# A change to a kernel

A Trainium2 kernel in raw Bass for eight cores. Each change is traced through the code before it is run; then its result is given, and at the end why.

## The inputs

From the reference program:

~~~python
kernel_name = 'mk_seq_preln_d1_jaxref_2048_1e8b78'
def setup_inputs(seed: int = 0):
    np.random.seed(seed)
    _w = jnp.asarray
    def _L0_attn_setup():
        import jax, jax.numpy as jnp
        import numpy as np
        B, S, D, H, DK, DL, DR = (2, 2048, 2048, 16, 128, 512, 64)
        EPS = 1e-06
        def _rmsnorm(x, w):
            return x * jax.lax.rsqrt(jnp.mean(x * x, axis=-1, keepdims=True) + EPS) * w
        def _rope_tables(seq_len, d):
            quarter = d // 4
            freq = (1.0 / 10000.0) ** jnp.linspace(0.0, 1.0, quarter, dtype=jnp.float32)
            freq = jnp.concatenate([freq, jnp.zeros((quarter,), jnp.float32)])
            theta = jnp.arange(seq_len, dtype=jnp.float32)[:, None] * freq[None, :]
            return (jnp.cos(theta), jnp.sin(theta))
        def _apply_rope(x, cos, sin):
            half = x.shape[-1] // 2
            x1, x2 = (x[..., :half], x[..., half:])
            c = cos[None, None, :, :]
            s = sin[None, None, :, :]
            y1 = x1 * c + x2 * s
            y2 = -x1 * s + x2 * c
            return jnp.concatenate([y1, y2], axis=-1)
        key = jax.random.key(seed)
        ks = jax.random.split(key, 9)
        w = lambda k, sh: jax.random.normal(k, sh, jnp.float32) * 0.02
        return {'x': jax.random.normal(ks[0], (B, S, D), jnp.float32), 'wq': w(ks[1], (D, H * DK)), 'w_kv_down': w(ks[2], (D, DL)), 'w_k_rope': w(ks[3], (DL, H * DR)), 'w_k_nope': w(ks[4], (DL, H * (DK - DR))), 'wv': w(ks[5], (DL, H * DK)), 'wo': w(ks[6], (H * DK, D)), 'q_norm_w': jnp.ones((DK,), jnp.float32), 'k_norm_w': jnp.ones((DK,), jnp.float32)}
    _L0_attn_in = _L0_attn_setup()
    def _L0_ffn_setup():
        import jax, jax.numpy as jnp
        import numpy as np
        D_MODEL = 2048
        D_FF = 8192
        BATCH = 4
        SEQ = 2048
        MAX_EXP = 4
        NUM_BITS = 8
        C_CHUNKS = 2
        SCALE = 0.1
        def _pow2_ternary(key, out_dim, in_dim, max_exp):
            k1, k2 = jax.random.split(key)
            t = jax.random.randint(k1, (out_dim, in_dim), -1, 2).astype(jnp.float32)
            e = jax.random.randint(k2, (out_dim, in_dim), 0, max_exp + 1).astype(jnp.float32)
            return t * jnp.exp2(-e)
        def _lookup_act(h):
            total_bits = NUM_BITS * C_CHUNKS
            qmax = 2 ** (total_bits - 1) - 1
            qmin = -2 ** (total_bits - 1)
            q = jnp.clip(jnp.round(h / SCALE), qmin, qmax)
            return jax.nn.gelu(q * SCALE)
        key = jax.random.key(seed)
        kx, k1, k2 = jax.random.split(key, 3)
        x = jax.random.normal(kx, (BATCH, SEQ, D_MODEL), dtype=jnp.float32)
        W1 = _pow2_ternary(k1, D_FF, D_MODEL, MAX_EXP)
        W2 = _pow2_ternary(k2, D_MODEL, D_FF, MAX_EXP)
        return {'x': x, 'W1': W1, 'W2': W2}
    _L0_ffn_in = _L0_ffn_setup()
    _d = {
        "L0_attn_x": _L0_attn_in["x"],
        "L0_attn_wq": _L0_attn_in["wq"],
        "L0_attn_w_kv_down": _L0_attn_in["w_kv_down"],
        "L0_attn_w_k_rope": _L0_attn_in["w_k_rope"],
        "L0_attn_w_k_nope": _L0_attn_in["w_k_nope"],
        "L0_attn_wv": _L0_attn_in["wv"],
        "L0_attn_wo": _L0_attn_in["wo"],
        "L0_attn_q_norm_w": _L0_attn_in["q_norm_w"],
        "L0_attn_k_norm_w": _L0_attn_in["k_norm_w"],
        "L0_ffn_W1": _L0_ffn_in["W1"],
        "L0_ffn_W2": _L0_ffn_in["W2"],
    }
    _x0 = _d["L0_attn_x"]
    _d["L0_attn_x"] = jax.random.normal(jax.random.fold_in(jax.random.key(seed), 1), (8, 2048, 2048), dtype=_x0.dtype)
    del _x0
    return _d
~~~

## The kernel

This version passes the check below. Parts that the changes do not touch are left out, as marked.

~~~python
import contextlib
import numpy as np
import concourse.bass as bass
import concourse.mybir as mybir
from concourse.alu_op_type import AluOpType as OP
from concourse.bass_utils import run_bass_kernel_spmd
F32 = mybir.dt.float32
BF16 = mybir.dt.bfloat16
AF = mybir.ActivationFunctionType
AX = mybir.AxisListType.X
S, D, H, DK, DL, DFF = 2048, 2048, 16, 128, 512, 8192
M32 = float(np.float32(1.5 * 2 ** 23))
M64 = float(1.5 * 2 ** 52)
PI_LO = float(np.nextafter(np.float32(np.pi), np.float32(0.0)))
INV_2PI = float(np.float32(1.0 / (2.0 * np.pi)))
C2PI_HI = 6.28125
C2PI_LO = float(2.0 * np.pi - 6.28125)
EXP_ROOM = 75.0
LAST = 639
PERM = list(range(0, 16)) + list(range(32, 48)) + list(range(16, 32)) + list(range(48, 128))
FREQ = [float(f) for f in
        np.float32(1.0 / 10000.0) ** np.linspace(0.0, 1.0, 16, dtype=np.float32)]
BASE = 16512
# ... lines 24 to 26 left out
MISC = R34 + 65536
def steps():
    out = []
    for g in range(4):
        for qb in range(4):
            for hh in range(4):
                for kt in range(4 * qb + 4):
                    out.append((g, qb, hh, kt))
    return out
STEPS = steps()
UNIT_END = [n for n, (g, qb, hh, kt) in enumerate(STEPS) if kt == 4 * qb + 3]
def unit_of(n):
    g, qb, hh, kt = STEPS[n]
    return g * 16 + qb * 4 + hh
def diag_of(n):
    g, qb, hh, kt = STEPS[n]
    return kt - 4 * qb
DIAG_UPTO = [sum(1 for m in range(n + 1) if diag_of(m) >= 0) for n in range(640)]
def kb_of(i):
    if i < 4:
        return -27 + 5 * i
    if i < 8:
        return -5 + 5 * (i - 4)
    if i < 16:
        return 15 + 8 * (i - 8)
    return 80 + 9 * (i - 16)
KB = {kb_of(i): i for i in range(64)}
K_SQ, K_V, K_RED, K_RS, K_NORM, K_TR = 1, 3, 4, 5, 8, 11
IT0 = -28
QKV0 = 57
TSEQ = sorted([(kb_of(i) + K_TR, 0, i) for i in range(64)] +
              [(UNIT_END[u] + 6, 1, u) for u in range(64)])
TIDX = {(kind, i): e for e, (it, kind, i) in enumerate(TSEQ)}
TAT = {}
for _e, (_it, _kind, _i) in enumerate(TSEQ):
    TAT.setdefault(_it, []).append((_kind, _i))
QSEQ = [(r // 4, 4 * tb + r % 4) for tb in range(4) for r in range(8)] + \
       [(g, tc) for g in (2, 3) for tc in range(16)]
QEND = [max(n for n in range(64) if QSEQ[n][0] == g) for g in range(4)]
LN_TR = {3: 4, 5: 5, 6: 6, 7: 7, 9: 8, 11: 9, 13: 10, 15: 11, 17: 12, 19: 13, 21: 14, 23: 15}
LN_PREP = {0: 4, 2: 5, 3: 6, 5: 7, 6: 8, 8: 9, 10: 10, 12: 11, 14: 12, 16: 13, 18: 14, 20: 15}
NPRE, NRING = 4, 12
def w_index(tb, part, k):
    return tb * 128 + part * 64 + k
def a_pos(fc):
    if fc < 16:
        return 32 + fc
    if fc < 48:
        return fc - 16
    return fc
def build_nc():
    nc = bass.Bass("TRN2", target_bir_lowering=False)
    def din(name, shape):
        return nc.dram_tensor(name, shape, F32, kind="ExternalInput").ap()
    x_h = din("x", [S, D])
    wkv_h = din("wkvp", [128, 16, 512])
# ... lines 83 to 88 left out
    qw_h = din("qw", [DK, 1])
    kw_h = din("kw", [DK, 1])
    qwr_h = din("qwr", [1, DK])
    kwr_h = din("kwr", [1, DK])
    out_h = nc.dram_tensor("out", [S, D], F32, kind="ExternalOutput").ap()
    w1b_h = nc.dram_tensor("w1b", [64, 128, 2048], BF16, kind="Internal").ap()
    w2b_h = nc.dram_tensor("w2b", [64, 128, 2048], BF16, kind="Internal").ap()
    x2_h = nc.dram_tensor("x2s", [S, D], F32, kind="Internal").ap()
    def sb(name, shape, dt, off):
        return nc.alloc_sbuf_tensor_at(name, [128] + shape, dt, offset=off).ap()
# ... lines 99 to 112 left out
    ln1T = sb("ln1T", [16, 16, 128], BF16, R1)
# ... lines 114 to 119 left out
    latT = sb("latT", [4, 2048], BF16, R34)
    wkv = sb("wkv", [16, 512], BF16, R34 + 16384)
    wk = sb("wk", [4, 2048], BF16, R34 + 16384)
    wq = [sb("wq0", [16, 512], BF16, R34 + 32768), sb("wq1", [16, 512], BF16, R34 + 49152)]
# ... lines 124 to 132 left out
    Z = MISC + 2560
# ... lines 134 to 136 left out
    qn = [sb(f"qn{i}", [4, 128], BF16, Z + 4096 + 1024 * i) for i in range(2)]
    avt = [sb(f"avt{i}", [4, 128], BF16, Z + 4096 + 1024 * i) for i in range(2)]
    rt1 = sb("rt1", [4, 2, 16], F32, Z + 6144)
    rt2 = sb("rt2", [4, 2, 16], F32, Z + 6656)
    ktoka = [sb(f"ktoka{i}", [4, 128], BF16, Z + 7168 + 1024 * i) for i in range(2)]
    ktokb = [sb(f"ktokb{i}", [4, 128], BF16, R34 + 49152 + 1024 * i) for i in range(4)]
    ktok = [ktoka[i % 2] if i < 5 else ktokb[i % 4] for i in range(64)]
    KFREE = [None if i < 2 or 5 <= i < 9 else i - 2 if i < 5 else i - 4 for i in range(64)]
    ksq = sb("ksq", [4, 128], F32, Z + 9216)
    t1 = [sb(f"t1{i}", [512], F32, Z + 2048 * i) for i in range(2)]
    t2 = [sb(f"t2{i}", [512], F32, Z + 4096 + 2048 * i) for i in range(2)]
    V0 = Z + 11264
    sqj = sb("sqj", [4, 128], BF16, V0 + 1056)
# ... lines 150 to 160 left out
    kwc = sb("kwc", [1], F32, V0 + 800)
    qwc = sb("qwc", [1], F32, V0 + 832)
# ... lines 163 to 168 left out
    qwb = sb("qwb", [128], F32, R2 + 12288)
    kwb = sb("kwb", [128], F32, R2 + 12800)
    qkm = sb("qkm", [2], F32, R2 + 13312)
    bnd = sb("bnd", [1], F32, R2 + 13344)
    def view(ap, off, dims):
        return bass.AP(ap.tensor, ap.offset + off, [[ap.ap[0][0], 128]] + dims)
    with contextlib.ExitStack() as stk:
        bank = [stk.enter_context(nc.psum_tensor(f"b{i}", [128, 512], F32))[:, :]
                for i in range(8)]
        bankh = [b.bitcast(BF16) for b in bank]
        def sem(name):
            return stk.enter_context(nc.semaphore(name))
        def sems(name, n):
            return [stk.enter_context(nc.semaphore(f"{name}{i}")) for i in range(n)]
        d_sm = sem("d_sm")
        d_xa = sems("d_xa", 3)
        d_kv = sem("d_kv")
        d_wq = sems("d_wq", 4)
# ... lines 187 to 207 left out
        s_ln = sem("s_ln")
        s_lT = sem("s_lT")
        s_lE = sem("s_lE")
        s_m2 = sem("s_m2")
        s_r2 = sem("s_r2")
        s_n2 = sem("s_n2")
        s_a2 = sem("s_a2")
# ... lines 215 to 217 left out
        s_latE = sem("s_latE")
        s_Q = sem("s_Q")
        s_qss = sem("s_qss")
        s_qsd = sem("s_qsd")
        s_qn = sem("s_qn")
        s_qro = sem("s_qro")
        s_qT = sem("s_qT")
        s_qE = sem("s_qE")
# ... lines 226 to 248 left out
        s_f2E = sem("s_f2E")
        def sync_prog(sy):
            sy.dma_start(out=xa[0], in_=x_h[0:128, :]).then_inc(d_xa[0], 16)
            sy.dma_start(out=qwc, in_=qw_h).then_inc(d_sm, 16)
            sy.dma_start(out=kwc, in_=kw_h).then_inc(d_sm, 16)
            sy.dma_start(out=qwb, in_=bass.AP(qwr_h.tensor, 0, [[0, 128], [1, 128]])
                         ).then_inc(d_sm, 16)
            sy.dma_start(out=kwb, in_=bass.AP(kwr_h.tensor, 0, [[0, 128], [1, 128]])
                         ).then_inc(d_sm, 16)
            for c in range(1, 16):
                if c >= 3:
                    sy.wait_ge(s_ln, c - 2)
                sy.dma_start(out=xa[c % 3], in_=x_h[c * 128:(c + 1) * 128, :]
                             ).then_inc(d_xa[c % 3], 16)
            sy.wait_ge(s_av, 480)
            for c in range(3):
                sy.dma_start(out=xd[c], in_=x_h[c * 128:(c + 1) * 128, :]).then_inc(d_xd[c], 16)
            sy.wait_ge(d_c[0], 128)
            sy.wait_ge(s_av, 640)
            for w in range(NPRE):
                sy.dma_start(out=wpre[w], in_=w1b_h[w]).then_inc(d_wp[w], 16)
            for c in range(16):
                sy.wait_ge(s_woE, 4 * c + 4)
                sy.dma_start(out=x2_h[c * 128:(c + 1) * 128, :], in_=xd[c % 3]
                             ).then_inc(d_xs[c % 3], 16)
                if c + 3 < 16:
                    sy.wait_ge(s_a2, c + 1)
                    sy.wait_ge(d_xs[c % 3], 16 * (c // 3 + 1))
                    sy.dma_start(out=xd[c % 3], in_=x_h[(c + 3) * 128:(c + 4) * 128, :]
                                 ).then_inc(d_xd[c % 3], 16)
            for c in range(3):
                sy.wait_ge(d_xs[c], 16 * len(range(c, 16, 3)))
            sy.wait_ge(s_wo, 64)
            for w in range(NPRE, 512):
                tb, part, k = w // 128, w % 128 // 64, w % 64
                r = w - NPRE
                if tb == 0 and k % 8 == 0:
                    sy.wait_ge(d_c[part * 8 + k // 8], 128)
                if r >= NRING:
                    sy.wait_ge(s_w, w - NRING + 1)
                if part == 1 and k % 16 == 4:
                    dq = k // 16
                    for tcl in range(4):
                        m = (tb * 4 + dq) * 4 + tcl
                        if m >= 8:
                            sy.wait_ge(d_o[m % 8], 16 * (m // 8))
                        row = (tb * 4 + tcl) * 128
                        sy.dma_start(out=xr[m % 8],
                                     in_=x2_h[row:row + 128, dq * 512:(dq + 1) * 512]
                                     ).then_inc(d_xr[m % 8], 16)
                src = (w1b_h if part == 0 else w2b_h)[k]
                sy.dma_start(out=wr[r % NRING], in_=src).then_inc(d_w[r % NRING], 16)
            for i in range(8):
                sy.wait_ge(d_o[i], 16 * 8)
        def gpsimd_prog(g):
            def load_cast(out, in_, sm):
                g.dma_start(out=out, in_=in_, max_dma_last_dim=8192).then_inc(sm, 16)
            def cast_batch(b):
                if b >= 3:
                    g.wait_ge(d_c[b - 3], 128)
                src, dst, k0 = (w1_h, w1b_h, 8 * b) if b < 8 else (w2_h, w2b_h, 8 * (b - 8))
                for k in range(k0, k0 + 8):
                    g.dma_start(out=dst[k], in_=src[k]).then_inc(d_c[b], 16)
            def load_halves(out, in_, sm):
                for p in range(2):
                    load_cast(out[:, 8 * p:8 * p + 8, :], in_[:, 8 * p:8 * p + 8, :], sm)
# ... lines 315 to 328 left out
                            base=0, channel_multiplier=1)
            g.affine_select(tri, tri, pattern=[[1, 128]], compare_op=OP.is_ge, fill=0.0,
                            base=0, channel_multiplier=-1).then_inc(s_cst, 1)
            load_halves(wkv, wkv_h, d_kv)
            g.wait_ge(d_sm, 64)
            g.memset(qwc[0:32, :], 1.0).then_inc(s_cst, 1)
            g.wait_ge(s_ln, 1)
            load_halves(wq[1], wq_h[1], d_wq[1])
            g.wait_ge(s_Q, 12)
            cast_batch(0)
            g.wait_ge(s_Q, 20)
            cast_batch(1)
            g.wait_ge(s_Q, QEND[0] + 1)
            load_halves(wq[0], wq_h[2], d_wq[2])
            g.wait_ge(s_lat, 16)
            load_cast(wk, wk_h, d_wk)
            g.wait_ge(s_Q, QEND[1] + 1)
            load_halves(wq[1], wq_h[3], d_wq[3])
            cast_batch(2)
            g.wait_ge(s_Q, 40)
            cast_batch(3)
            g.wait_ge(s_Q, QEND[2] + 1)
            load_cast(wv, wv_h, d_wv)
            cast_batch(4)
            g.wait_ge(s_Q, 57)
            g.memset(vt[0][:, :, :, 128:129], 1.0).then_inc(s_ones, 1)
            def key_part(it):
                if it - K_SQ in KB:
                    i = KB[it - K_SQ]
                    g.wait_ge(s_kc, i + 1)
                    if i >= 1:
                        g.wait_ge(s_kred, i)
                    g.tensor_tensor(ksq, ktok[i], ktok[i], OP.mult).then_inc(s_ksq, 1)
                if it - K_RS in KB:
                    i = KB[it - K_RS]
                    g.wait_ge(s_kred, i + 1)
                    g.tensor_scalar(kms, kss[i % 2], 128.0 * 1e-6, None, OP.add).then_inc(s_kms, 1)
                    g.wait_ge(s_kms, i + 1)
                    g.tensor_tensor(krs[i % 2], kms, half, OP.pow).then_inc(s_krs, 1)
            for it in range(IT0, 0):
                key_part(it)
            g.wait_ge(s_Q, 64)
            g.memset(vt[1][:, :, :, 128:129], 1.0).then_inc(s_ones, 1)
            for it in range(0, 643):
                key_part(it)
                if it % 48 == 20 and 5 + it // 48 < 16:
                    cast_batch(5 + it // 48)
                if it == 518:
                    g.wait_ge(s_T, TIDX[0, 63] + 1)
                    g.wait_ge(s_V, 64)
                    for q in range(4):
                        load_cast(wo[q], wo_h[q], d_wo[q])
        def rope(v, buf, ct, st, tc):
            xv = view(buf, 0, [[128, 4], [16, 2], [1, 16]])
            v.tensor_tensor(rt1, xv, ct, OP.mult)
            v.tensor_tensor(rt2, xv, st, OP.mult)
            v.drain()
            v.tensor_tensor(buf[:, :, 0:16], rt1[:, :, 0, :], rt2[:, :, 1, :], OP.add)
            return v.tensor_tensor(buf[:, :, 16:32], rt1[:, :, 1, :], rt2[:, :, 0, :], OP.subtract)
        def vector_prog(v):
# ... lines 389 to 407 left out
            def stats(c):
                v.wait_ge(d_xa[c % 3], 16 * (c // 3 + 1))
                for j in range(4):
                    v.bn_stats(bn[c % 2][:, j, :], xa[c % 3][:, 512 * j:512 * j + 512])
                v.drain()
                v.bn_aggr(mv[c % 2], bn[c % 2]).then_inc(s_st, 1)
            def factors(c):
                v.wait_ge(s_sd, c + 1)
                v.reciprocal(rr[c % 2], sd[c % 2])
                v.drain()
                v.scalar_tensor_tensor(nm[c % 2], mv[c % 2][:, 0:1], -1.0, rr[c % 2],
                                       OP.mult, OP.mult).then_inc(s_rn, 1)
            def ln_copy(c):
                for p in range(2):
                    v.wait_ge(s_lT, 2 * c + p + 1)
                    v.tensor_copy(view(ln1T, c * 2048 + p * 1024, [[1, 1024]]), bankh[6 + p]
                                  ).then_inc(s_lE, 1)
            stats(0)
            stats(1)
            factors(0)
# ... lines 428 to 459 left out
            def q_post(n):
                g, tc = QSEQ[n]
                v.wait_ge(s_qsd, n + 1)
                v.reciprocal(qr[n % 2], qsd[n % 2])
                v.drain()
                if n >= 2:
                    v.wait_ge(s_qT, n - 1)
                v.tensor_tensor(qn[n % 2], view(bank[n % 2], 0, [[128, 4], [1, 128]]),
                                view(qr[n % 2], 0, [[1, 4], [0, 128]]), OP.mult).then_inc(s_qn, 1)
                v.drain()
                rope(v, qn[n % 2], view(cq, tc * 32, [[0, 4], [16, 2], [1, 16]]),
                     view(sq, tc * 32, [[0, 4], [16, 2], [1, 16]]), tc).then_inc(s_qro, 1)
            def q_copy(n):
                g, tc = QSEQ[n]
                v.wait_ge(s_qT, n + 1)
                v.tensor_scalar(qT[:, 4 * g:4 * g + 4, tc * 128:(tc + 1) * 128],
                                view(bankh[2 + n % 2], 0, [[128, 4], [1, 128]]), qwc, None,
                                OP.mult).then_inc(s_qE, 1)
            def key_part(it):
                if it - K_RED in KB:
                    i = KB[it - K_RED]
                    g, kt = i // 16, i % 16
                    if g >= 2 and kt == 0:
                        v.wait_ge(s_av, 160 * (g - 1))
                    v.wait_ge(s_V, i + 1)
                    if i == 0:
                        v.wait_ge(s_Q, 57)
                    if i == 16:
                        v.wait_ge(s_Q, 64)
                    v.tensor_copy(vt[g % 2][:, kt, :, 0:128],
                                  view(bank[6], 0, [[128, 4], [1, 128]])).then_inc(s_vE, 1)
                    v.wait_ge(s_ksq, i + 1)
                    v.tensor_reduce(kss[i % 2], ksq, axis=AX, op=OP.add).then_inc(s_kred, 1)
                if it - K_NORM in KB:
                    i = KB[it - K_NORM]
                    v.wait_ge(s_krs, i + 1)
                    v.tensor_tensor(ktok[i], ktok[i],
                                    view(krs[i % 2], 0, [[1, 4], [0, 128]]), OP.mult)
                    v.drain()
                    tc = i % 16
                    rope(v, ktok[i], view(ck, tc * 16, [[0, 4], [0, 2], [1, 16]]),
                         view(sk, tc * 16, [[0, 4], [0, 2], [1, 16]]), tc).then_inc(s_kro, 1)
            def key_copy(i):
                g, kt = i // 16, i % 16
                v.wait_ge(s_T, TIDX[0, i] + 1)
                v.tensor_scalar(kT[g % 2][:, :, kt * 128:(kt + 1) * 128],
                                view(bankh[7], 0, [[128, 4], [1, 128]]), kwc, None,
                                OP.mult).then_inc(s_TE, 1)
            def out_copy(u):
                g, qb, hh = u // 16, u // 4 % 4, u % 4
                v.wait_ge(s_T, TIDX[1, u] + 1)
                v.tensor_copy(qT[:, 4 * g + hh, qb * 512:(qb + 1) * 512], bankh[7][:, 0:512]
                              ).then_inc(s_TE, 1)
            v.wait_ge(s_cst, 2)
            for n in range(64):
                if n in LN_PREP:
                    stats(LN_PREP[n])
                q_post(n)
                if n >= 1:
                    q_copy(n - 1)
                if n in LN_PREP:
                    factors(LN_PREP[n])
                if n in LN_TR:
                    ln_copy(LN_TR[n])
                if n >= QKV0:
                    for it in range(IT0 + 4 * (n - QKV0), IT0 + 4 * (n - QKV0) + 4):
                        key_part(it)
                        for kind, i in TAT.get(it, []):
                            key_copy(i)
            q_copy(63)
            def av_out(u):
                b = 2 + 2 * (u % 2)
                if u >= 2:
                    v.wait_ge(s_T, TIDX[1, u - 2] + 1)
                v.wait_ge(s_av, UNIT_END[u] + 1)
                for p in range(2):
                    v.reciprocal(rl[:, 2 * p:2 * p + 2], view(bank[b + p], 128, [[129, 2]]))
                v.drain()
                for p in range(2):
                    v.tensor_tensor(avt[u % 2][:, 2 * p:2 * p + 2, :],
                                    view(bank[b + p], 0, [[129, 2], [1, 128]]),
                                    view(rl, 2 * p, [[1, 2], [0, 128]]), OP.mult
                                    ).then_inc(s_avE, 1)
            for it in range(0, 644):
                if 1 <= it <= 640 and diag_of(it - 1) >= 0:
                    n = it - 1
                    c0 = 128 * diag_of(n)
                    v.wait_ge(s_exp, n + 1)
# ... lines 548 to 557 left out
            def factors2(c):
                v.wait_ge(s_r2, c + 1)
                v.reciprocal(rr[c % 2], sd[c % 2])
                v.drain()
                v.scalar_tensor_tensor(nm[c % 2], mv[c % 2][:, 0:1], -1.0, rr[c % 2],
                                       OP.mult, OP.mult).then_inc(s_n2, 1)
            def ln_copy2(c):
                for p in range(2):
                    v.wait_ge(s_T2, 2 * c + p + 1)
                    v.tensor_copy(qT[:, 8 * p:8 * p + 8, c * 128:(c + 1) * 128],
                                  view(bankh[6 + p], 0, [[128, 8], [1, 128]])).then_inc(s_E2, 1)
# ... lines 569 to 584 left out
            def f1_out(tb, fc):
                k = tb * 64 + fc
                v.wait_ge(s_w, w_index(tb, 0, fc) + 1)
                v.tensor_scalar(t1[k % 2], bank[4 * (tb % 2) + fc % 4], M32, -M32, OP.add, OP.add
                                ).then_inc(s_f1a, 1)
                v.drain()
                if k >= 2:
                    v.wait_ge(s_gel, k - 1)
                v.tensor_scalar(t2[k % 2], t1[k % 2], 32767.0, -32768.0, OP.min, OP.max
                                ).then_inc(s_f1b, 1)
# ... lines 595 to 608 left out
                        v.tensor_tensor(xr[m % 8], bank[b0 + tcl], xr[m % 8], OP.add
                                        ).then_inc(s_f2E, 1)
        def scalar_prog(s):
            s.wait_ge(s_ang, 1)
            s.activation(tb_s, tb_r, AF.Sin).then_inc(s_sin, 1)
            s.activation(tb_h, tb_r, AF.Sin, scale=0.5).then_inc(s_sin, 1)
            def root(c):
                s.wait_ge(s_st, c + 1)
                s.activation(sd[c % 2], mv[c % 2][:, 1:2], AF.Sqrt, bias=eps1).then_inc(s_sd, 1)
            def apply(c):
                s.wait_ge(s_rn, c + 1)
                if c >= 2:
                    s.wait_ge(s_lT, 2 * (c - 2) + 2)
                s.activation(lna[c % 2], xa[c % 3], AF.Identity, scale=rr[c % 2], bias=nm[c % 2]
                             ).then_inc(s_ln, 1)
            root(0)
            root(1)
            apply(0)
            s.wait_ge(s_bnd, 1)
            s.activation(nb, bnd, AF.Sqrt, scale=128.0).then_inc(s_bsq, 1)
            for c in range(1, 3):
                root(c + 1)
                apply(c)
            apply(3)
            def key_part(it):
                if it in KB:
                    i = KB[it]
                    s.wait_ge(s_K, i + 1)
                    if KFREE[i] is not None:
                        s.wait_ge(s_T, TIDX[0, KFREE[i]] + 1)
                    s.activation(view(ktok[i], 0, [[1, 512]]), bank[6], AF.Copy
                                 ).then_inc(s_kc, 1)
            for n in range(64):
                if n in LN_PREP:
                    root(LN_PREP[n])
                if n < 32 and n % 8 == 4:
                    tb = n // 8
                    for dl in range(4):
                        i = 4 * tb + dl
                        s.wait_ge(s_lat, i + 1)
                        s.activation(latT[:, dl, tb * 512:tb * 512 + 512], bank[4 + i % 2], AF.Copy
                                     ).then_inc(s_latE, 1)
                s.wait_ge(s_Q, n + 1)
                if n >= 2:
                    s.wait_ge(s_qn, n - 1)
                for hh in range(4):
                    a = s.activation(sqj[:, hh, :], bank[n % 2][:, hh * 128:(hh + 1) * 128], AF.Square,
                                     accum_out=qss[n % 2][:, hh:hh + 1])
                a.then_inc(s_qss, 1)
                s.wait_ge(s_qss, n + 1)
                s.activation(qsd[n % 2], qss[n % 2], AF.Sqrt, scale=1.0 / 128.0, bias=epsq
                             ).then_inc(s_qsd, 1)
                if n in LN_PREP:
                    apply(LN_PREP[n])
                if n >= QKV0:
                    for it in range(IT0 + 4 * (n - QKV0), IT0 + 4 * (n - QKV0) + 4):
                        key_part(it)
            s.wait_ge(s_nb, 1)
            for it in range(0, 643):
                if it <= LAST:
                    c0 = 128 * max(diag_of(it), 0)
                    s.wait_ge(s_S, it + 1)
# ... lines 671 to 694 left out
        def tensor_prog(t):
            def ln_t(c):
                t.wait_ge(s_ln, c + 1)
                for p in range(2):
                    if c >= 1:
                        t.wait_ge(s_lE, 2 * (c - 1) + p + 1)
                    for i in range(8):
                        dc = 8 * p + i
                        tr = t.transpose(bankh[6 + p][:, i * 128:(i + 1) * 128],
                                         lna[c % 2][:, dc * 128:(dc + 1) * 128], ident)
                    tr.then_inc(s_lT, 1)
            def latent(tb, dl):
                i = tb * 4 + dl
                if i >= 2:
                    t.wait_ge(s_latE, i - 1)
                for dc in range(16):
                    mm = t.matmul(bank[4 + i % 2], wkv[:, dc, dl * 128:(dl + 1) * 128],
                                  ln1T[:, 4 * tb:4 * tb + 4, dc, :],
                                  start=(dc == 0), stop=(dc == 15))
                mm.then_inc(s_lat, 1)
            def q_mm(n):
                g, tc = QSEQ[n]
                if tc == 0:
                    t.wait_ge(d_wq[g], 32)
                if g == 0:
                    t.wait_ge(s_lE, 2 * tc + 2)
                if n >= 2:
                    t.wait_ge(s_qn, n - 1)
                for dc in range(16):
                    mm = t.matmul(bank[n % 2], ln1T[:, tc, dc, :], wq[g % 2][:, dc, :],
                                  start=(dc == 0), stop=(dc == 15))
                mm.then_inc(s_Q, 1)
            def q_t(n):
                t.wait_ge(s_qro, n + 1)
                if n >= 2:
                    t.wait_ge(s_qE, n - 1)
                for hh in range(4):
                    tr = t.transpose(bankh[2 + n % 2][:, hh * 128:(hh + 1) * 128],
                                     qn[n % 2][:, hh, :], ident)
                tr.then_inc(s_qT, 1)
            def key_part(it):
                if it in KB:
                    i = KB[it]
                    if i == 0:
                        t.wait_ge(d_wk, 16)
                        t.wait_ge(s_latE, 16)
                        t.wait_ge(s_lE, 32)
                    else:
                        t.wait_ge(s_vE, i)
                    g, kt = i // 16, i % 16
                    for dl in range(4):
                        mm = t.matmul(bank[6], latT[:, dl, kt * 128:(kt + 1) * 128],
                                      wk[:, dl, g * 512:(g + 1) * 512],
                                      start=(dl == 0), stop=(dl == 3))
                    mm.then_inc(s_K, 1)
                if it - K_V in KB:
                    i = KB[it - K_V]
                    if i == 0:
                        t.wait_ge(d_wv, 16)
                    t.wait_ge(s_kc, i + 1)
                    g, kt = i // 16, i % 16
                    for dl in range(4):
                        mm = t.matmul(bank[6], latT[:, dl, kt * 128:(kt + 1) * 128],
                                      wv[:, dl, g * 512:(g + 1) * 512],
                                      start=(dl == 0), stop=(dl == 3))
                    mm.then_inc(s_V, 1)
            def key_t(i):
                e = TIDX[0, i]
                if e >= 1:
                    t.wait_ge(s_TE, e)
                t.wait_ge(s_kro, i + 1)
                for hh in range(4):
                    tr = t.transpose(bankh[7][:, hh * 128:(hh + 1) * 128], ktok[i][:, hh, :],
                                     ident)
                tr.then_inc(s_T, 1)
            def out_t(u):
                t.wait_ge(s_TE, TIDX[1, u])
                t.wait_ge(s_avE, 2 * u + 2)
                for qc in range(4):
                    tr = t.transpose(bankh[7][:, qc * 128:(qc + 1) * 128], avt[u % 2][:, qc, :],
                                     ident)
                tr.then_inc(s_T, 1)
            t.wait_ge(s_cst, 1)
            for c in range(4):
                ln_t(c)
            for n in range(64):
                q_mm(n)
                if n in LN_TR:
                    ln_t(LN_TR[n])
                if n >= 1:
                    q_t(n - 1)
                if n < 32 and n % 8 == 3:
                    if n == 3:
                        t.wait_ge(d_kv, 32)
                    for dl in range(4):
                        latent(n // 8, dl)
                if n >= QKV0:
                    for it in range(IT0 + 4 * (n - QKV0), IT0 + 4 * (n - QKV0) + 4):
                        key_part(it)
                        for kind, i in TAT.get(it, []):
                            key_t(i)
            q_t(63)
            t.wait_ge(s_qE, 64)
            t.wait_ge(s_ones, 2)
            def score(n):
                g, qb, hh, kt = STEPS[n]
                c0 = 128 * max(diag_of(n), 0)
                if hh == 0 and kt >= 4 * qb:
                    t.wait_ge(s_TE, TIDX[0, 16 * g + kt] + 1)
                if n >= 2:
                    t.wait_ge(s_exp, n - 1)
                t.matmul(bank[n % 2][:, c0:512], kT[g % 2][:, hh, kt * 128:(kt + 1) * 128],
                         qT[:, 4 * g + hh, qb * 512 + c0:(qb + 1) * 512],
                         start=True, stop=True).then_inc(s_S, 1)
            def weigh(n):
                g, qb, hh, kt = STEPS[n]
                u, j = unit_of(n), diag_of(n)
                b = 2 + 2 * (u % 2)
                if kt == 0 and u >= 2:
                    t.wait_ge(s_avE, 2 * (u - 2) + 2)
                if hh == 0 and kt >= 4 * qb:
                    t.wait_ge(s_vE, 16 * g + kt + 1)
                if j >= 0:
                    t.wait_ge(s_msk, DIAG_UPTO[n])
                else:
                    t.wait_ge(s_exp, n + 1)
                for qc in range(max(j, 0), 4):
                    mm = t.matmul(bank[b + qc // 2][:, (qc % 2) * 129:(qc % 2) * 129 + 129],
                                  pt[n % 4][:, qc * 128:(qc + 1) * 128], vt[g % 2][:, kt, hh, :],
                                  start=(kt == 0 and qc % 2 == 0), stop=(j == qc and qc % 2 == 1))
                mm.then_inc(s_av, 1)
            for it in range(0, 644):
                if it <= LAST:
                    score(it)
                key_part(it)
                for kind, i in TAT.get(it, []):
                    if kind == 0:
                        key_t(i)
# ... lines 833 to 869 left out
            def wait_weight(w):
                if w < NPRE:
                    t.wait_ge(d_wp[w], 16)
                    return wpre[w]
                r = w - NPRE
                t.wait_ge(d_w[r % NRING], 16 * (r // NRING + 1))
                return wr[r % NRING]
# ... lines 877 to 892 left out
            def f2_bank_free(tb, dq, tcl):
                if dq == 0:
                    if tb == 0:
                        t.wait_ge(s_E2, 32)
                    else:
                        t.wait_ge(s_f2E, ((tb - 1) * 4 + 3) * 4 + tcl + 1)
                elif dq == 1:
                    t.wait_ge(s_f1a, tb * 64 + 61 + tcl)
                else:
                    t.wait_ge(s_f2E, (tb * 4 + dq - 2) * 4 + tcl + 1)
# ... lines 903 to 906 left out
                def one(fs, tcl):
                    fc = fq * 4 + fs
                    if fc == 0:
                        f2_bank_free(tb, dq, tcl)
                    if dq == 0 and tcl == 0:
                        t.wait_ge(s_gel, tb * 64 + fc + 1)
                    col = a_pos(fc)
                    return t.matmul(bank[b0 + tcl], act[:, col, tcl * 128:(tcl + 1) * 128],
                                    wt[:, fs * 512:(fs + 1) * 512],
                                    start=(fc == 0), stop=(fc == 63))
# ... lines 917 to 942 left out
_NC_CACHE = None
def kernel(L0_attn_x, L0_attn_wq, L0_attn_w_kv_down, L0_attn_w_k_rope,
# ... lines 945 to 949 left out
    wq = np.asarray(L0_attn_wq, dtype=f32).reshape(D, H, DK)[:, :, PERM].reshape(D, H * DK)
    wkv = np.asarray(L0_attn_w_kv_down, dtype=f32)
# ... lines 952 to 971 left out
    if _NC_CACHE is None:
        _NC_CACHE = build_nc()
# ... lines 974 to 978 left out
~~~

## The check

Each version is built for the chip and then run in the instruction-level simulator with its race detector on. The run must end, and the outputs must be finite and agree with the reference within bounds. A version can fail by a data race, a semaphore race, a deadlock, NaN or inf, wrong values, a read of memory that it has not written, or a refusal by the build. The simulator fills memory that was never written with NaN and refuses most reads of bytes that still belong to an earlier tile.

## Change 1, to the kernel above

~~~diff
--- before.py
+++ after.py
@@ -43,17 +43,19 @@
     return kt - 4 * qb
 DIAG_UPTO = [sum(1 for m in range(n + 1) if diag_of(m) >= 0) for n in range(640)]
 def kb_of(i):
-    if i < 4:
-        return -27 + 5 * i
+    if i < 6:
+        return (-26, -22, -18, -14, -6, -2)[i]
     if i < 8:
-        return -5 + 5 * (i - 4)
+        return 4 + 5 * (i - 6)
     if i < 16:
         return 15 + 8 * (i - 8)
     return 80 + 9 * (i - 16)
 KB = {kb_of(i): i for i in range(64)}
-K_SQ, K_V, K_RED, K_RS, K_NORM, K_TR = 1, 3, 4, 5, 8, 11
+K_SQ, K_V, K_RED, K_RS, K_NORM, K_TR = 1, 2, 3, 4, 8, 11
 IT0 = -28
 QKV0 = 57
+def its_of(n):
+    return range(IT0 + 4 * (n - QKV0), IT0 + 4 * (n - QKV0) + 4)
 TSEQ = sorted([(kb_of(i) + K_TR, 0, i) for i in range(64)] +
               [(UNIT_END[u] + 6, 1, u) for u in range(64)])
 TIDX = {(kind, i): e for e, (it, kind, i) in enumerate(TSEQ)}
@@ -63,6 +65,14 @@
 QSEQ = [(r // 4, 4 * tb + r % 4) for tb in range(4) for r in range(8)] + \
        [(g, tc) for g in (2, 3) for tc in range(16)]
 QEND = [max(n for n in range(64) if QSEQ[n][0] == g) for g in range(4)]
+TILES = []
+for _n in range(64):
+    TILES.append(("q", _n))
+    if _n < 32 and _n % 8 == 3:
+        TILES += [("l", _n // 8 * 4 + _d) for _d in range(4)]
+TPOS = {x: m for m, x in enumerate(TILES)}
+QBANK = [(0, 1, 4, 5)[TPOS["q", n] % 4] for n in range(64)]
+LBANK = [(0, 1, 4, 5)[TPOS["l", i] % 4] for i in range(16)]
 LN_TR = {3: 4, 5: 5, 6: 6, 7: 7, 9: 8, 11: 9, 13: 10, 15: 11, 17: 12, 19: 13, 21: 14, 23: 15}
 LN_PREP = {0: 4, 2: 5, 3: 6, 5: 7, 6: 8, 8: 9, 10: 10, 12: 11, 14: 12, 16: 13, 18: 14, 20: 15}
 NPRE, NRING = 4, 12
@@ -140,8 +150,8 @@
     rt2 = sb("rt2", [4, 2, 16], F32, Z + 6656)
     ktoka = [sb(f"ktoka{i}", [4, 128], BF16, Z + 7168 + 1024 * i) for i in range(2)]
     ktokb = [sb(f"ktokb{i}", [4, 128], BF16, R34 + 49152 + 1024 * i) for i in range(4)]
-    ktok = [ktoka[i % 2] if i < 5 else ktokb[i % 4] for i in range(64)]
-    KFREE = [None if i < 2 or 5 <= i < 9 else i - 2 if i < 5 else i - 4 for i in range(64)]
+    ktok = [ktoka[i % 2] if i < 6 else ktokb[i % 4] for i in range(64)]
+    KFREE = [None if i < 2 or 6 <= i < 10 else i - 2 if i < 6 else i - 4 for i in range(64)]
     ksq = sb("ksq", [4, 128], F32, Z + 9216)
     t1 = [sb(f"t1{i}", [512], F32, Z + 2048 * i) for i in range(2)]
     t2 = [sb(f"t2{i}", [512], F32, Z + 4096 + 2048 * i) for i in range(2)]
@@ -208,6 +218,7 @@
         s_ln = sem("s_ln")
         s_lT = sem("s_lT")
         s_lE = sem("s_lE")
+        s_lF = sem("s_lF")
         s_m2 = sem("s_m2")
         s_r2 = sem("s_r2")
         s_n2 = sem("s_n2")
@@ -249,12 +260,6 @@
         s_f2E = sem("s_f2E")
         def sync_prog(sy):
             sy.dma_start(out=xa[0], in_=x_h[0:128, :]).then_inc(d_xa[0], 16)
-            sy.dma_start(out=qwc, in_=qw_h).then_inc(d_sm, 16)
-            sy.dma_start(out=kwc, in_=kw_h).then_inc(d_sm, 16)
-            sy.dma_start(out=qwb, in_=bass.AP(qwr_h.tensor, 0, [[0, 128], [1, 128]])
-                         ).then_inc(d_sm, 16)
-            sy.dma_start(out=kwb, in_=bass.AP(kwr_h.tensor, 0, [[0, 128], [1, 128]])
-                         ).then_inc(d_sm, 16)
             for c in range(1, 16):
                 if c >= 3:
                     sy.wait_ge(s_ln, c - 2)
@@ -329,27 +334,32 @@
                             base=0, channel_multiplier=1)
             g.affine_select(tri, tri, pattern=[[1, 128]], compare_op=OP.is_ge, fill=0.0,
                             base=0, channel_multiplier=-1).then_inc(s_cst, 1)
-            load_halves(wkv, wkv_h, d_kv)
             g.wait_ge(d_sm, 64)
             g.memset(qwc[0:32, :], 1.0).then_inc(s_cst, 1)
-            g.wait_ge(s_ln, 1)
+            g.wait_ge(d_wq[0], 32)
+            load_halves(wkv, wkv_h, d_kv)
+            g.wait_ge(d_kv, 32)
             load_halves(wq[1], wq_h[1], d_wq[1])
-            g.wait_ge(s_Q, 12)
+            g.wait_ge(s_Q, 8)
             cast_batch(0)
+            g.wait_ge(s_Q, 14)
+            cast_batch(1)
             g.wait_ge(s_Q, 20)
-            cast_batch(1)
+            cast_batch(2)
             g.wait_ge(s_Q, QEND[0] + 1)
             load_halves(wq[0], wq_h[2], d_wq[2])
             g.wait_ge(s_lat, 16)
             load_cast(wk, wk_h, d_wk)
             g.wait_ge(s_Q, QEND[1] + 1)
             load_halves(wq[1], wq_h[3], d_wq[3])
-            cast_batch(2)
-            g.wait_ge(s_Q, 40)
+            g.wait_ge(s_Q, 34)
             cast_batch(3)
+            g.wait_ge(s_Q, 41)
+            cast_batch(4)
             g.wait_ge(s_Q, QEND[2] + 1)
             load_cast(wv, wv_h, d_wv)
-            cast_batch(4)
+            g.wait_ge(s_Q, 51)
+            cast_batch(5)
             g.wait_ge(s_Q, 57)
             g.memset(vt[0][:, :, :, 128:129], 1.0).then_inc(s_ones, 1)
             def key_part(it):
@@ -371,8 +381,8 @@
             g.memset(vt[1][:, :, :, 128:129], 1.0).then_inc(s_ones, 1)
             for it in range(0, 643):
                 key_part(it)
-                if it % 48 == 20 and 5 + it // 48 < 16:
-                    cast_batch(5 + it // 48)
+                if it % 46 == 20 and 6 + it // 46 < 16:
+                    cast_batch(6 + it // 46)
                 if it == 518:
                     g.wait_ge(s_T, TIDX[0, 63] + 1)
                     g.wait_ge(s_V, 64)
@@ -418,10 +428,8 @@
                 v.scalar_tensor_tensor(nm[c % 2], mv[c % 2][:, 0:1], -1.0, rr[c % 2],
                                        OP.mult, OP.mult).then_inc(s_rn, 1)
             def ln_copy(c):
-                for p in range(2):
-                    v.wait_ge(s_lT, 2 * c + p + 1)
-                    v.tensor_copy(view(ln1T, c * 2048 + p * 1024, [[1, 1024]]), bankh[6 + p]
-                                  ).then_inc(s_lE, 1)
+                v.wait_ge(s_lT, 2 * c + 1)
+                v.tensor_copy(view(ln1T, c * 2048, [[1, 1024]]), bankh[6]).then_inc(s_lE, 1)
             stats(0)
             stats(1)
             factors(0)
@@ -464,7 +472,7 @@
                 v.drain()
                 if n >= 2:
                     v.wait_ge(s_qT, n - 1)
-                v.tensor_tensor(qn[n % 2], view(bank[n % 2], 0, [[128, 4], [1, 128]]),
+                v.tensor_tensor(qn[n % 2], view(bank[QBANK[n]], 0, [[128, 4], [1, 128]]),
                                 view(qr[n % 2], 0, [[1, 4], [0, 128]]), OP.mult).then_inc(s_qn, 1)
                 v.drain()
                 rope(v, qn[n % 2], view(cq, tc * 32, [[0, 4], [16, 2], [1, 16]]),
@@ -510,27 +518,32 @@
                 v.wait_ge(s_T, TIDX[1, u] + 1)
                 v.tensor_copy(qT[:, 4 * g + hh, qb * 512:(qb + 1) * 512], bankh[7][:, 0:512]
                               ).then_inc(s_TE, 1)
+            def key_steps(its):
+                for it in its:
+                    key_part(it)
+                    for kind, i in TAT.get(it, []):
+                        key_copy(i)
             v.wait_ge(s_cst, 2)
             for n in range(64):
                 if n in LN_PREP:
                     stats(LN_PREP[n])
+                if n >= QKV0:
+                    key_steps(its_of(n)[0:2])
                 q_post(n)
-                if n >= 1:
-                    q_copy(n - 1)
+                if n >= 2:
+                    q_copy(n - 2)
                 if n in LN_PREP:
                     factors(LN_PREP[n])
                 if n in LN_TR:
                     ln_copy(LN_TR[n])
                 if n >= QKV0:
-                    for it in range(IT0 + 4 * (n - QKV0), IT0 + 4 * (n - QKV0) + 4):
-                        key_part(it)
-                        for kind, i in TAT.get(it, []):
-                            key_copy(i)
-            q_copy(63)
+                    key_steps(its_of(n)[2:4])
             def av_out(u):
                 b = 2 + 2 * (u % 2)
                 if u >= 2:
                     v.wait_ge(s_T, TIDX[1, u - 2] + 1)
+                else:
+                    v.wait_ge(s_qT, 64)
                 v.wait_ge(s_av, UNIT_END[u] + 1)
                 for p in range(2):
                     v.reciprocal(rl[:, 2 * p:2 * p + 2], view(bank[b + p], 128, [[129, 2]]))
@@ -541,6 +554,8 @@
                                     view(rl, 2 * p, [[1, 2], [0, 128]]), OP.mult
                                     ).then_inc(s_avE, 1)
             for it in range(0, 644):
+                if it < 2:
+                    q_copy(62 + it)
                 if 1 <= it <= 640 and diag_of(it - 1) >= 0:
                     n = it - 1
                     c0 = 128 * diag_of(n)
@@ -609,6 +624,12 @@
                         v.tensor_tensor(xr[m % 8], bank[b0 + tcl], xr[m % 8], OP.add
                                         ).then_inc(s_f2E, 1)
         def scalar_prog(s):
+            s.dma_start(out=qwc, in_=qw_h).then_inc(d_sm, 16)
+            s.dma_start(out=kwc, in_=kw_h).then_inc(d_sm, 16)
+            s.dma_start(out=qwb, in_=bass.AP(qwr_h.tensor, 0, [[0, 128], [1, 128]])
+                        ).then_inc(d_sm, 16)
+            s.dma_start(out=kwb, in_=bass.AP(kwr_h.tensor, 0, [[0, 128], [1, 128]])
+                        ).then_inc(d_sm, 16)
             s.wait_ge(s_ang, 1)
             s.activation(tb_s, tb_r, AF.Sin).then_inc(s_sin, 1)
             s.activation(tb_h, tb_r, AF.Sin, scale=0.5).then_inc(s_sin, 1)
@@ -621,15 +642,24 @@
                     s.wait_ge(s_lT, 2 * (c - 2) + 2)
                 s.activation(lna[c % 2], xa[c % 3], AF.Identity, scale=rr[c % 2], bias=nm[c % 2]
                              ).then_inc(s_ln, 1)
+            def ln_copy(c):
+                s.wait_ge(s_lT, 2 * c + 2)
+                s.activation(view(ln1T, c * 2048 + 1024, [[1, 1024]]), bankh[7], AF.Copy
+                             ).then_inc(s_lF, 1)
             root(0)
             root(1)
             apply(0)
             s.wait_ge(s_bnd, 1)
             s.activation(nb, bnd, AF.Sqrt, scale=128.0).then_inc(s_bsq, 1)
-            for c in range(1, 3):
-                root(c + 1)
-                apply(c)
+            root(2)
+            apply(1)
+            ln_copy(0)
+            root(3)
+            apply(2)
+            ln_copy(1)
             apply(3)
+            ln_copy(2)
+            ln_copy(3)
             def key_part(it):
                 if it in KB:
                     i = KB[it]
@@ -646,13 +676,16 @@
                     for dl in range(4):
                         i = 4 * tb + dl
                         s.wait_ge(s_lat, i + 1)
-                        s.activation(latT[:, dl, tb * 512:tb * 512 + 512], bank[4 + i % 2], AF.Copy
+                        s.activation(latT[:, dl, tb * 512:tb * 512 + 512], bank[LBANK[i]], AF.Copy
                                      ).then_inc(s_latE, 1)
+                if n >= QKV0:
+                    key_part(its_of(n)[0])
+                    key_part(its_of(n)[1])
                 s.wait_ge(s_Q, n + 1)
                 if n >= 2:
                     s.wait_ge(s_qn, n - 1)
                 for hh in range(4):
-                    a = s.activation(sqj[:, hh, :], bank[n % 2][:, hh * 128:(hh + 1) * 128], AF.Square,
+                    a = s.activation(sqj[:, hh, :], bank[QBANK[n]][:, hh * 128:(hh + 1) * 128], AF.Square,
                                      accum_out=qss[n % 2][:, hh:hh + 1])
                 a.then_inc(s_qss, 1)
                 s.wait_ge(s_qss, n + 1)
@@ -660,10 +693,13 @@
                              ).then_inc(s_qsd, 1)
                 if n in LN_PREP:
                     apply(LN_PREP[n])
+                if n in LN_TR:
+                    ln_copy(LN_TR[n])
                 if n >= QKV0:
-                    for it in range(IT0 + 4 * (n - QKV0), IT0 + 4 * (n - QKV0) + 4):
-                        key_part(it)
+                    key_part(its_of(n)[2])
+                    key_part(its_of(n)[3])
             s.wait_ge(s_nb, 1)
+            s.wait_ge(s_qro, 64)
             for it in range(0, 643):
                 if it <= LAST:
                     c0 = 128 * max(diag_of(it), 0)
@@ -697,33 +733,40 @@
                 t.wait_ge(s_ln, c + 1)
                 for p in range(2):
                     if c >= 1:
-                        t.wait_ge(s_lE, 2 * (c - 1) + p + 1)
+                        t.wait_ge(s_lE if p == 0 else s_lF, c)
                     for i in range(8):
                         dc = 8 * p + i
                         tr = t.transpose(bankh[6 + p][:, i * 128:(i + 1) * 128],
                                          lna[c % 2][:, dc * 128:(dc + 1) * 128], ident)
                     tr.then_inc(s_lT, 1)
+            def bank_free(m):
+                if m >= 4:
+                    kind, k = TILES[m - 4]
+                    if kind == "q":
+                        t.wait_ge(s_qn, k + 1)
+                    else:
+                        t.wait_ge(s_latE, k + 1)
             def latent(tb, dl):
                 i = tb * 4 + dl
-                if i >= 2:
-                    t.wait_ge(s_latE, i - 1)
+                bank_free(TPOS["l", i])
                 for dc in range(16):
-                    mm = t.matmul(bank[4 + i % 2], wkv[:, dc, dl * 128:(dl + 1) * 128],
+                    mm = t.matmul(bank[LBANK[i]], wkv[:, dc, dl * 128:(dl + 1) * 128],
                                   ln1T[:, 4 * tb:4 * tb + 4, dc, :],
                                   start=(dc == 0), stop=(dc == 15))
                 mm.then_inc(s_lat, 1)
-            def q_mm(n):
+            def q_mm(n, part=range(16)):
                 g, tc = QSEQ[n]
                 if tc == 0:
                     t.wait_ge(d_wq[g], 32)
                 if g == 0:
-                    t.wait_ge(s_lE, 2 * tc + 2)
-                if n >= 2:
-                    t.wait_ge(s_qn, n - 1)
-                for dc in range(16):
-                    mm = t.matmul(bank[n % 2], ln1T[:, tc, dc, :], wq[g % 2][:, dc, :],
+                    t.wait_ge(s_lE, tc + 1)
+                    t.wait_ge(s_lF, tc + 1)
+                bank_free(TPOS["q", n])
+                for dc in part:
+                    mm = t.matmul(bank[QBANK[n]], ln1T[:, tc, dc, :], wq[g % 2][:, dc, :],
                                   start=(dc == 0), stop=(dc == 15))
-                mm.then_inc(s_Q, 1)
+                if part[-1] == 15:
+                    mm.then_inc(s_Q, 1)
             def q_t(n):
                 t.wait_ge(s_qro, n + 1)
                 if n >= 2:
@@ -738,7 +781,8 @@
                     if i == 0:
                         t.wait_ge(d_wk, 16)
                         t.wait_ge(s_latE, 16)
-                        t.wait_ge(s_lE, 32)
+                        t.wait_ge(s_lE, 16)
+                        t.wait_ge(s_lF, 16)
                     else:
                         t.wait_ge(s_vE, i)
                     g, kt = i // 16, i % 16
@@ -774,27 +818,32 @@
                     tr = t.transpose(bankh[7][:, qc * 128:(qc + 1) * 128], avt[u % 2][:, qc, :],
                                      ident)
                 tr.then_inc(s_T, 1)
+            def key_steps(its):
+                for it in its:
+                    key_part(it)
+                    for kind, i in TAT.get(it, []):
+                        key_t(i)
             t.wait_ge(s_cst, 1)
             for c in range(4):
                 ln_t(c)
             for n in range(64):
-                q_mm(n)
+                if n < QKV0:
+                    q_mm(n)
+                else:
+                    q_mm(n, range(0, 8))
+                    key_steps(its_of(n)[0:2])
+                    q_mm(n, range(8, 16))
                 if n in LN_TR:
                     ln_t(LN_TR[n])
-                if n >= 1:
-                    q_t(n - 1)
+                if n >= 2:
+                    q_t(n - 2)
                 if n < 32 and n % 8 == 3:
                     if n == 3:
                         t.wait_ge(d_kv, 32)
                     for dl in range(4):
                         latent(n // 8, dl)
                 if n >= QKV0:
-                    for it in range(IT0 + 4 * (n - QKV0), IT0 + 4 * (n - QKV0) + 4):
-                        key_part(it)
-                        for kind, i in TAT.get(it, []):
-                            key_t(i)
-            q_t(63)
-            t.wait_ge(s_qE, 64)
+                    key_steps(its_of(n)[2:4])
             t.wait_ge(s_ones, 2)
             def score(n):
                 g, qb, hh, kt = STEPS[n]
@@ -803,6 +852,10 @@
                     t.wait_ge(s_TE, TIDX[0, 16 * g + kt] + 1)
                 if n >= 2:
                     t.wait_ge(s_exp, n - 1)
+                else:
+                    t.wait_ge(s_qn, 61 + n)
+                if n == 480:
+                    t.wait_ge(s_qE, 64)
                 t.matmul(bank[n % 2][:, c0:512], kT[g % 2][:, hh, kt * 128:(kt + 1) * 128],
                          qT[:, 4 * g + hh, qb * 512 + c0:(qb + 1) * 512],
                          start=True, stop=True).then_inc(s_S, 1)
@@ -812,6 +865,8 @@
                 b = 2 + 2 * (u % 2)
                 if kt == 0 and u >= 2:
                     t.wait_ge(s_avE, 2 * (u - 2) + 2)
+                elif kt == 0:
+                    t.wait_ge(s_qE, 64)
                 if hh == 0 and kt >= 4 * qb:
                     t.wait_ge(s_vE, 16 * g + kt + 1)
                 if j >= 0:
@@ -826,6 +881,8 @@
             for it in range(0, 644):
                 if it <= LAST:
                     score(it)
+                if it < 2:
+                    q_t(62 + it)
                 key_part(it)
                 for kind, i in TAT.get(it, []):
                     if kind == 0:
~~~

### Trace

1. The diff, hunk by hunk.
- `kb_of`: slots -26, -22, -18, -14, -6, -2, then 4, 9; `K_V, K_RED, K_RS` become 2, 3, 4; `K_TR` stays 11. `its_of` is added.
- `TILES`, `TPOS`, `QBANK`, `LBANK`: query and latent tiles rotate over banks 0, 1, 4, 5.
- `ktok`, `KFREE`: tiles 0 to 5 use the two `ktoka` buffers, later ones `ktokb`.
- New semaphore `s_lF`; bank 7's half of the LN copy moves to the scalar engine.
- The four `d_sm` loads move from the sync to the scalar queue.
- gpsimd: loads and cast batches are reordered.
- vector: `q_copy` lags by two, key steps are split around `q_post`, `av_out` gets `s_qT` 64.
- scalar: key steps are split, waits on `s_qro` 64.
- tensor: `bank_free`, split `q_mm`, `q_t` lagging by two, waits in `score` and `weigh`.

2. LN copies. `ln_t(c)` waits `s_lE` >= c for bank 6 and `s_lF` >= c for bank 7. Vector copies bank 6 after `s_lT` 2c+1, scalar copies bank 7 after 2c+2. Start: `apply(1)`, `ln_copy(0)` (needs `s_lT` 2, from `ln_t(0)`, which needs `s_ln` 1 only), `apply(2)`, which needs `s_lT` 2, `ln_copy(1)`, `apply(3)`, which needs `s_lT` 4. Does `ln_t(2)` wait for something later than `apply(2)`? It waits `s_lF` 2, from `ln_copy(1)`, which needs only `ln_t(1)`. At n = 3, `ln_copy(4)` on scalar needs `s_lT` 10 from `ln_t(4)`, issued after `q_mm(3)` with `s_ln` 5 given by `apply(4)` at n = 0. Readers take both counters: `t.wait_ge(s_lE, tc + 1)` and `t.wait_ge(s_lF, tc + 1)`. Closed.

3. Bank rotation. `TILES` begins q0, q1, q2, q3, l0, l1, l2, l3, q4. l0 is position 4, bank 0, and waits `s_qn` 1; l3 waits `s_qn` 4. `q_post(3)` needs `s_qT` 2, from `q_t(1)`, issued at n = 3 before the latents. q4 is position 8, bank 0, and waits `s_latE` 1, produced by the scalar at n = 4 before its own wait for `s_Q` 5. No cycle, and each reuse waits for the reader of the previous tile in that bank.

4. Lagged transposes. `q_post(n)` waits `s_qT` n-1, which is `q_t(n-2)`, issued after `q_mm(n)`; `q_t(n-2)` waits `s_qro` n-1 from `q_post(n-2)`, and `s_qE` n-3 from `q_copy(n-4)`, done at vector trip n-2. Consistent.

5. Moved `d_sm` loads: four increments of 16, and the printed wait is for 64; scalar issues them before its first wait. The gpsimd order `d_sm`, `d_wq[0]`, `d_kv`, `wq[1]` is an order of loads; the issue of `wq[0]` lies in left-out lines of gpsimd_prog.

6. `ktokb` lies at `R34 + 49152`, the bytes of `wq[1]`. Its first writer is i = 6 at slot 4, in the scalar loop from 0, after that engine's `s_Q` 64 at n = 63. `KFREE` for 6 to 9 is None and for 10 is 6, the same buffer 2. That overlap is ordered.

7. Now the early key tiles. `KFREE[2]` = 0, since 2 is neither below 2 nor in 6..9 and is below 6. Tile 2 shares `ktoka[0]` with tile 0. Scalar at slot -18 (tile 2):
`s.wait_ge(s_K, i + 1)` needs 3;
`s.wait_ge(s_T, TIDX[0, KFREE[i]] + 1)` needs `TIDX[0, 0] + 1`.
The smallest entry of `TSEQ` is (-26 + 11, 0, 0) = (-15, 0, 0), so `TIDX[0, 0]` is 0 and the wait is for `s_T` >= 1. Only then is `s_kc` raised to 3.

8. Who raises `s_T` to 1? The printed increments are in `key_t` and `out_t`, both on the tensor engine. `out_t` entries start at slot `UNIT_END[0] + 6` = 9. So the first is `key_t(0)`, from `TAT[-15]`. Where does tensor reach slot -15? `its_of(57)` is -28..-25, `its_of(58)` -24..-21, `its_of(59)` -20..-17, `its_of(60)` -16..-13. At n = 60, after the first eight matmuls of `q_mm(60)`, `key_steps(its_of(n)[0:2])` runs slots -16, then -15.

9. What does slot -16 demand on tensor? `it - K_V` = -16 - 2 = -18, which is tile 2 in `KB`. The lines are `t.wait_ge(s_kc, i + 1)` with i = 2, so `s_kc` >= 3, before the V matmul of tile 2. `TAT` has nothing at -16 or before. Tensor therefore stands at slot -16 waiting for `s_kc` 3, with `key_t(0)` behind it at slot -15.

10. Can scalar deliver `s_kc` 3 by another way? The printed increment of `s_kc` is the copy in scalar `key_part`, once per tile: tile 0 at -26, tile 1 at -22, tile 2 at -18. Tile 2's copy sits behind `s_T` >= 1. Scalar at n = 59 runs slots -18 and -17 in its second pair, so it blocks there. Scalar waits for tensor's `key_t(0)`; tensor waits for scalar's tile 2 copy. The cycle has two members and no timing can break it.

11. Is this cycle old? With the earlier constants tile 2 was at -17, its V matmul at -17 + 3 = -14, and `key_t(0)` at -27 + 11 = -16, so the transpose came two slots before the V matmul. Now V is at -16 and the transpose at -15. The margin went from plus two to minus one. Tile 3 repeats it: V at -12, `key_t(1)` at -22 + 11 = -11.

12. Does execution reach that point? Tile 0: K at -26, scalar copy at n = 57; V at -24 at n = 58 after `s_kc` 1; the vector copy in the RED part at -23 after `s_V` 1, raising `s_vE` to 1. Tile 1's K at -22 waits `s_vE` 1; V at -20 waits `s_kc` 2; RED at -19 gives `s_vE` 2. Tile 2's K at -18 waits `s_vE` 2 and raises `s_K` to 3. Split `q_mm` uses banks 0, 1, 4, 5 while keys use 6 and 7, so the split accumulation is undisturbed. Tensor proceeds to -16 at n = 60 and stops.

13. Remaining places, briefly. `score(0)` and `score(1)` wait `s_qn` 61 and 62; tiles q60 to q63 occupy four distinct banks. The scalar's `s_qro` 64 and the `s_qE` 64 in `weigh` protect the later reuse. Those places lie beyond the stop.

14. Weighing: no unordered access was found before n = 60 in the printed lines, while the two-engine cycle between `s_kc` >= 3 and `s_T` >= 1 holds on every schedule. The forecast is a hang during the last query tiles, with vector and gpsimd waiting behind the blocked pair.

Verdict before the run: it deadlocks (chance of passing: 3 in 100).

### Result

The version deadlocked.

~~~text
DeadlockException: Deadlock detected!
simulate(): machine quiescent with 5 timeline(s) still parked — deadlock:
  Core 0: ACT waits for PE, PE waits for ACT.
  Core 0: ACT is stuck at I-7688 (EventSemaphore, just before kernel.py:669): s_T (Sem208) is 0 and must be >= 1. PE I-11927 (Matmult, kernel.py:811) would add 1, but comes 9 instructions after I-11918, where PE is stuck; 127 more instructions would add to it.
  Core 0: PE is stuck at I-11918 (EventSemaphore, just before kernel.py:801): s_kc (Sem201) is 2 and must be >= 3. ACT I-7689 (Activation, kernel.py:669) would add 1, but comes 1 instruction after I-7688, where ACT is stuck; 61 more instructions would add to it.
  Core 0: SP is stuck at I-198 (EventSemaphore, just before kernel.py:270): s_av (Sem213) is 0 and must be >= 480. PE I-12094 (Matmult, kernel.py:877) would add 1, but comes 176 instructions after I-11918, where PE is stuck; 639 more instructions would add to it.
  Core 0: DVE is stuck at I-3123 (EventSemaphore, just before kernel.py:497): s_V (Sem200) is 2 and must be >= 3. PE I-11922 (Matmult, kernel.py:801) would add 1, but comes 4 instructions after I-11918, where PE is stuck; 61 more instructions would add to it.
  Core 0: PL is stuck at I-1551 (EventSemaphore, just before kernel.py:371): s_kc (Sem201) is 2 and must be >= 3. ACT I-7689 (Activation, kernel.py:669) would add 1, but comes 1 instruction after I-7688, where ACT is stuck; 61 more instructions would add to it.
~~~

## Trying a fix

Steps 7 to 10 found it: ACT's `s_T` >= 1 awaits PE's `key_t(0)` at slot -15, while PE waits for `s_kc` >= 3 at slot -16. Shared-buffer tiles 8 slots apart need K_TR - K_V below 8; K_TR 9 supplies it, and K_NORM 6 keeps its lead.

~~~diff
--- before.py
+++ after.py
@@ -52,5 +52,5 @@
     return 80 + 9 * (i - 16)
 KB = {kb_of(i): i for i in range(64)}
-K_SQ, K_V, K_RED, K_RS, K_NORM, K_TR = 1, 2, 3, 4, 8, 11
+K_SQ, K_V, K_RED, K_RS, K_NORM, K_TR = 1, 2, 3, 4, 6, 9
 IT0 = -28
 QKV0 = 57
~~~

`key_t(0)` moves to slot -17, before tile 2's V matmul at -16; `key_t(1)` moves to -13, before -12. Later reuses have wider gaps. With K_NORM 6, NORM of tile i-1 again precedes RED of tile i, so `kms` is rewritten only after its reader. `TSEQ` interleaves differently with the output transposes, but both engines follow it. Left-out main-loop lines, or a race hidden behind the hang, remain the risk. Chance of passing: 80 in 100.

The patched version passed the check.

The run confirms the reordered transposes; the patched version was not run on a chip. It cures the cycle for tile 2 and, by the same offset, for tile 3. It gives up slack on all 64 tiles: RS to NORM falls from four slots to two, also where the buffers were never short. K_NORM 6 was not tested apart from K_TR 9, so its need is not proven, and neither is the worry over `kms`.

## Why change 1 failed

The code decides this: an in-order engine must issue the release of a reused buffer before its own first wait on the buffer's next user. The pairing comes from `ktok[i]`, which is `ktoka[i % 2] if i < 6`, so tile 2 takes tile 0's buffer.

Before the change these two tiles stood ten slots apart and `K_TR - K_V` was 8, which left the transpose first.

A chip would hang too: each engine follows its own instruction stream, and the Trainium skill's "Debugging Trainium Hangs" lists an unsatisfiable set of semaphore waits as a cause of hangs.

The trace in hindsight. Steps 7 to 10 decided it, and the patched version bears them out. Step 12's approach to the stop is borne out by the first message. Step 11's slots recount correctly: -14 and -16 before, -16 and -15 after.

Step 5 left the issue of `wq[0]` to unseen lines; step 6 relies on a scalar loop that is only partly printed. The failing run reached the key tiles, so the start-up, bank rotation and lagged transposes of steps 2 to 4 did not block before then. Step 13's waits lay beyond that stop; the patched version ran through them and passed, with no second fault behind the hang.

To carry over. When the stage offsets of a software pipeline are shortened on in-order engines, recompute for each reused buffer whether the release (here `key_t(i - 2)`) is still issued before the same engine's first wait on the buffer's next user (here the V part's `s_kc` wait).
